# A change to a kernel

A Trainium2 kernel in raw Bass. Each change is traced through the code before it is run; then its result is given, and at the end why.

## The inputs

The reference program's inputs, by name, type and shape:

~~~text
x: float32 [1250, 1024]
src: int32 [21250]
dst: int32 [21250]
edge_weight: float32 [21250]
L0_gnn_bias: float32 [1024]
L0_ffn_enc_W: float32 [1024, 256]
L0_ffn_enc_b: float32 [256]
L0_ffn_s2c_W: float32 [256, 64]
L0_ffn_s2c_b: float32 [64]
L0_ffn_rW1: float32 [64, 64]
L0_ffn_rb1: float32 [64]
L0_ffn_rW2: float32 [64, 8]
L0_ffn_rb2: float32 [8]
L0_ffn_We1: float32 [8, 64, 128]
L0_ffn_be1: float32 [8, 128]
L0_ffn_We2: float32 [8, 128, 64]
L0_ffn_be2: float32 [8, 64]
L0_ffn_c2s_W: float32 [64, 256]
L0_ffn_c2s_b: float32 [256]
L0_ffn_dec_W: float32 [256, 1024]
L0_ffn_dec_b: float32 [1024]
L0_ffn_ln_g: float32 [1024]
L0_ffn_ln_b: float32 [1024]
L1_gnn_W: float32 [1024, 1024]
L1_gnn_b: float32 [1024]
L1_ffn_w_gate: float32 [384, 1024]
L1_ffn_w_up: float32 [384, 1024]
L1_ffn_w_down: float32 [1024, 384]
~~~

## The kernel

This version passes the check below. Parts that the changes do not touch are left out, as marked.

~~~python
from contextlib import ExitStack
import concourse.bass as bass
import numpy as np
from concourse import mybir
F32 = mybir.dt.float32
F32R = mybir.dt.float32r
BF16 = mybir.dt.bfloat16
F16 = mybir.dt.float16
U16 = mybir.dt.uint16
U32 = mybir.dt.uint32
I32 = mybir.dt.int32
ALU = mybir.AluOpType
ACT = mybir.ActivationFunctionType
AX = mybir.AxisListType
RMAX = bass.bass_isa.ReduceOp.max
N = 1250
D = 1024
E = 21250
P = 125
TILES = N // P
PAIRS = TILES // 2
ET = E // P
EH = ET // 2
WIN = 32
BLOCKS = 40
# ... lines 26 to 32 stand in the diff
QI = 384
QC = QI // 128
PAIR = 2 * P
EPS = 1e-5
X3_STEPS = 5
LAYER0 = ("gnn_bias", "ffn_enc_W", "ffn_enc_b", "ffn_s2c_W", "ffn_s2c_b", "ffn_rW1", "ffn_rb1", "ffn_rW2",
          "ffn_rb2", "ffn_We1", "ffn_be1", "ffn_We2", "ffn_be2", "ffn_c2s_W", "ffn_c2s_b", "ffn_dec_W",
          "ffn_dec_b", "ffn_ln_g", "ffn_ln_b")
STEPS = 15
MAGIC = 12582912.0
class Link:
    def __init__(self, eng, sem, base=0):
        self.eng, self.sem, self.base, self.n = eng, sem, base, 0
    def __call__(self, ins):
        self.step(ins)
        self.wait()
    def step(self, ins):
        ins.then_inc(self.sem, 1)
        self.n += 1
    def wait(self):
        self.eng.wait_ge(self.sem, self.base + self.n)
def sb(nc, ctx, name, shape, dt=F32):
    return ctx.enter_context(nc.sbuf_tensor(name, shape, dt))
def psum(nc, ctx, name, shape, dt=F32):
    return ctx.enter_context(nc.psum_tensor(name, shape, dt))
def sems(nc, ctx, *names):
    return [ctx.enter_context(nc.semaphore(n)) for n in names]
def build_matrices(nc, src, dst, weight, x, X, ident, WT, CT, dinv, deg_dram):
    with ExitStack() as ctx:
# ... lines 62 to 69 stand in the diff
        first_i = sb(nc, ctx, "first_i", [EH, BLOCKS + 4], I32)
        first = sb(nc, ctx, "first", [EH, BLOCKS + 4])
        ends = sb(nc, ctx, "ends", [EH, 4])
        touch = sb(nc, ctx, "touch", [EH, 2, BLOCKS])
        marks = sb(nc, ctx, "marks", [EH, 4, BLOCKS])
# ... lines 75 to 82 stand in the diff
        counts = sb(nc, ctx, "counts", [128, 2, N])
        deg = sb(nc, ctx, "deg", [P, TILES])
        mhalf = sb(nc, ctx, "mhalf", [P, TILES])
        held = sb(nc, ctx, "held", [1, 4])
# ... lines 87 to 96 stand in the diff
        dve_link, pool_link = sems(nc, ctx, "dve_link", "pool_link")
        weights_in = sems(nc, ctx, "weights_in")[0]
        def chunk_pairs(eng, body):
# ... lines 100 to 105 stand in the diff
            for tile, ap in ((dst_i, dst), (src_i, src)):
                sp.dma_start(tile[:, :, :], ap.rearrange("(h q k) -> q h k", h=2, k=P)).then_inc(edges_in, 16)
            sp.dma_start(rows[:, 2], weight.rearrange("(h q k) -> q h k", h=2, k=P)).then_inc(edges_in, 16)
            copied, summed, read = (sp.alloc_register(n) for n in ("copied", "summed", "read"))
            for register, value in ((copied, 3), (summed, 1), (read, 3)):
                sp.reg_mov(register, value)
            def body(g, with_w, last):
                for par in range(2):
                    for q in range(4):
                        sp.wait_ge(block_copied, copied)
                        if q == 0:
                            sp.wait_ge(w_summed, summed)
                            sp.wait_ge(turned, read)
                        lanes = slice(32 * q, 32 * q + 32)
                        sp.dma_start(counts[lanes, par], block_out[0:32, q]).then_inc(moved[par][q], 16)
                        if with_w:
                            for k in range(3):
                                sp.dma_start(parts[lanes, par, k], block_out[32 * k + 32:32 * k + 64, q, 0:D]
                                             ).then_inc(moved[par][q], 16)
                        sp.reg_add(copied, copied, 1)
                        if q == 3:
                            sp.reg_add(summed, summed, 1)
                            sp.reg_add(read, read, 3)
            chunk_pairs(sp, body)
            sp.dma_start(deg_dram.rearrange("(b p) -> p b", p=WIN), degrees[0:32, :],
                         allow_slow_non_contiguous=True).then_inc(deg_out, 16)
            sp.wait_ge(deg_out, 16)
            sp.dma_start(deg[:, :], deg_dram[0:N].rearrange("(t p) -> p t", p=P),
                         allow_slow_non_contiguous=True).then_inc(deg_in, 16)
            sp.wait_ge(deg_in, 16)
        @block.gpsimd
        def _(pool):
            pool.memset(ident[:, :], 0.0).then_inc(pool_link, 1)
            pool.wait_ge(pool_link, 1)
            pool.affine_select(out=ident[:, :], in_=ident[:, :], compare_op=ALU.not_equal, fill=1.0, base=0,
                               pattern=[[-1, 128]], channel_multiplier=1).then_inc(ident_ready, 1)
            pool.iota(iota_i[:, :], [[1, BLOCKS * WIN]], base=0, channel_multiplier=0).then_inc(iota_ready, 1)
            pool.iota(first_i[:, 0:BLOCKS], [[WIN, BLOCKS]], base=0, channel_multiplier=0).then_inc(iota_ready, 1)
            pool.iota(first_i[:, BLOCKS:BLOCKS + 2], [[EH, 2]], base=1, channel_multiplier=1).then_inc(iota_ready, 1)
            pool.iota(first_i[:, BLOCKS + 2:], [[-EH, 2]], base=ET, channel_multiplier=-1).then_inc(iota_ready, 1)
            pool.memset(mhalf[:, :], -0.5).then_inc(iota_ready, 1)
            pool.wait_ge(marks_ready, 1)
            pool.partition_all_reduce(most[:, :, :], marks[:, :, :], EH, RMAX).then_inc(most_ready, 1)
            def hold(k):
                pool.tensor_tensor(held[:, k:k + 1], mhalf[0:1, 0:1], mhalf[0:1, 0:1], ALU.add)
            with pool.Fori(0, WCH // 2) as g:
                for par in range(2):
                    for q in range(4):
                        pool.wait_ge(moved[par][q], 64 * g + 64)
                    hold(2 * par)
                    c = 2 * g + par
                    out = WT[:, bass.ds(c, 1), :].rearrange("p a d -> p (a d)")
                    pool.tensor_tensor(out, parts[:, par, 0], parts[:, par, 1], ALU.add).then_inc(loop_link, 1)
                    pool.wait_ge(loop_link, c + 1)
                    hold(2 * par + 1)
                    pool.tensor_tensor(out, out, parts[:, par, 2], ALU.add).then_inc(w_summed, 1)
            pool.wait_ge(deg_in, 16)
            pool.tensor_scalar(deg[:, :], deg[:, :], 1.0, None, ALU.add).then_inc(pool_link, 1)
            pool.wait_ge(pool_link, 2)
            pool.wait_ge(iota_ready, 5)
            pool.tensor_tensor(dinv[:, :], deg[:, :], mhalf[:, :], ALU.pow).then_inc(dinv_ready, 1)
        @block.vector
        def _(dve):
            link = Link(dve, dve_link)
            dve.wait_ge(edges_in, 48)
            dve.tensor_copy(rows[:, 0], dst_i[:, :, :]).then_inc(rows_ready, 1)
            dve.tensor_copy(rows[:, 1], src_i[:, :, :]).then_inc(rows_ready, 1)
            dve.wait_ge(iota_ready, 4)
            dve.tensor_copy(iota_h[:, :], iota_i[:, :]).then_inc(dve_link, 1)
            link.n += 1
            dve.wait_ge(rows_ready, 1)
            link(dve.tensor_reduce(ends[:, 0:2], rows[:, 0], AX.X, ALU.min))
            link(dve.tensor_reduce(ends[:, 2:4], rows[:, 0], AX.X, ALU.max))
            link(dve.tensor_copy(first[:, :], first_i[:, :]))
            link(dve.tensor_scalar(ends[:, 0:2], ends[:, 0:2], -float(WIN), None, ALU.add))
            for h in range(2):
                link(dve.tensor_scalar(touch[:, h], first[:, 0:BLOCKS], ends[:, h:h + 1], None, ALU.is_gt))
                link(dve.scalar_tensor_tensor(touch[:, h], first[:, 0:BLOCKS], ends[:, 2 + h:3 + h], touch[:, h],
                                              ALU.is_le, ALU.mult))
                link(dve.tensor_scalar(marks[:, h], touch[:, h], first[:, BLOCKS + h:BLOCKS + h + 1], None,
                                       ALU.mult))
                ins = dve.tensor_scalar(marks[:, 2 + h], touch[:, h], first[:, BLOCKS + 2 + h:BLOCKS + 3 + h],
                                        None, ALU.mult)
                if h == 0:
# ... lines 190 to 200 stand in the diff
            dve.wait_ge(most_ready, 1)
# ... lines 202 to 233 stand in the diff
                ins = dve.tensor_tensor(CT[0:P, j, P * j:P * j + P], CT[0:P, j, P * j:P * j + P], ident[0:P, 0:P], ALU.add)
            ins.then_inc(diag_ready, 1)
# ... lines 236 to 242 stand in the diff
            pe.wait_ge(edges_in, 48)
            pe.wait_ge(rows_ready, 2)
            pe.wait_ge(ident_ready, 1)
            for k in range(3):
                for h in range(2):
# ... lines 248 to 281 stand in the diff
                for k in range(3):
                    pe.wait_ge(evacuated, 6 * g + 3 * par + k + 1)
                    for j in range(4 * k, min(4 * k + 4, TILES)):
                        ins = pe.transpose(TP[(k + par) % 2][0:P, 128 * (j % 4):128 * (j % 4) + 128],
                                           counts[:, par, P * j:P * j + P], ident[:, :])
                    ins.then_inc(turned, 1)
            def body(g, with_w, last):
                got = 64 * g + 64 if with_w else 64 * g + 16
                for k in (2, 3, 4, 5):
                    build(g, k)
                turn(g, 0, got)
                for k in (6, 7) + (() if last else (8, 9)):
                    build(g, k)
                turn(g, 1, got)
            build(0, 0)
            build(0, 1)
            chunk_pairs(pe, body)
        @block.scalar
        def _(act):
            for t in range(TILES):
                act.dma_start(X[:, t], x[P * t:P * t + P, :]).then_inc(x_in, 16)
            def copy(g, k, last_pair=False):
                b, q = 8 * g + k, k % 4
                act.wait_ge(block_built, b + 1)
                if k >= 8:
                    act.wait_ge(moved[1][q], 64 * g + 64)
                elif k >= 4:
                    act.wait_ge(moved[0][q], 64 * g + (64 if not last_pair else 16))
                act.activation(block_out[:, q], B[k % 2][:, 0:N], ACT.Copy,
                               accum_out=degrees[:, bass.ds(b, 1)]).then_inc(block_copied, 1)
            def evacuate(g, par):
                for k in range(3):
                    j, m = 4 * k, min(4, TILES - 4 * k)
                    act.wait_ge(turned, 6 * g + 3 * par + k + 7)
                    act.activation(CT[0:P, j:j + m, bass.ds(128 * (2 * g + par), 128)],
                                   TP[(k + par) % 2][0:P, 0:128 * m].rearrange("p (j d) -> p j d", j=m),
                                   ACT.Copy).then_inc(evacuated, 1)
            def body(g, with_w, last):
                for k in (2, 3, 4, 5):
                    copy(g, k, last)
                evacuate(g, 0)
                for k in (6, 7) + (() if last else (8, 9)):
                    copy(g, k, last)
                evacuate(g, 1)
            copy(0, 0)
            copy(0, 1)
            chunk_pairs(act, body)
            act.wait_ge(x_in, 16 * TILES)
def wait_at(eng, sem, value, carrier):
    eng.wait_ge(sem, value)
    if not isinstance(value, int):
        eng.nop(nofuse=True)
class Steps:
    def __init__(self, eng, sem, base, carrier):
        self.eng, self.sem, self.base, self.carrier, self.n = eng, sem, base, carrier, 0
    def __call__(self, ins):
        ins.then_inc(self.sem, 1)
        self.n += 1
        wait_at(self.eng, self.sem, self.base + self.n, self.carrier)
def tile_of(X, i):
    return X[:, bass.ds(i, 1), :].rearrange("p a d -> p (a d)")
def layer0(nc, weights, X, ident, WT, scale4, shift4, dinv):
    (bias0, enc_W, enc_b, s2c_W, s2c_b, rW1, rb1, rW2, rb2, We1, be1, We2, be2, c2s_W, c2s_b,
     dec_W, dec_b, ln_g, ln_b) = weights
    with ExitStack() as ctx:
        encW = sb(nc, ctx, "encW", [128, KD, H1])
        decW = sb(nc, ctx, "decW", [128, 2, D])
        s2cW = sb(nc, ctx, "s2cW", [128, 2, M1])
        rW1s = sb(nc, ctx, "rW1s", [M1, M1])
        rW2s = sb(nc, ctx, "rW2s", [M1, EX])
        We1s = sb(nc, ctx, "We1s", [M1, EX, 128])
        We2s = sb(nc, ctx, "We2s", [128, EX, M1])
        c2sW = sb(nc, ctx, "c2sW", [M1, H1])
        encb = sb(nc, ctx, "encb", [128, 2])
        s2cb = sb(nc, ctx, "s2cb", [M1, 1])
        rb1s = sb(nc, ctx, "rb1s", [M1, 1])
        be1s = sb(nc, ctx, "be1s", [128, EX])
        c2sb = sb(nc, ctx, "c2sb", [128, 2])
        rb2r = sb(nc, ctx, "rb2r", [P, EX])
        be2r = sb(nc, ctx, "be2r", [P, EX * M1])
# ... lines 362 to 410 left out
        def pairs(eng, prologue, body):
            prologue()
            with eng.Fori(0, LAST) as p:
# ... lines 414 to 419 left out
        def _(sp):
# ... lines 421 to 424 left out
            def row(v, n):
                return v.rearrange("(a n) -> a n", a=1).broadcast_to([P, n])
# ... lines 427 to 448 left out
        def _(pe):
            hold = pe.alloc_register("pe_hold0")
            pe.reg_mov(hold, 0)
            for free, n in ((tr_free, 2), (y_free, 2), (dec_free, 2), (f_done[0], 1), (f_done[1], 1), (f_ready, 12)):
                pe.sem_inc(free, n)
            def turn(p, k):
                xn = (xn1, xn2)[k - 1]
                wait_at(pe, xn_ready[k - 1], p + 1, hold)
                for j in range(4):
                    wait_at(pe, tr_free, fill(p, k) + j + 1, hold)
                    for c in range(2):
                        for s in range(2):
                            at, f = PAIR * c + P * s, 128 * (2 * j + c)
                            ins = pe.transpose(TR[j % 2][:, at:at + P], xn[:, s, f:f + 128], ident[0:P, 0:P])
# ... lines 463 to 550 left out
        def _(act):
            hold = act.alloc_register("act_hold0")
            act.reg_mov(hold, 0)
# ... lines 554 to 567 left out
            def body(p, n):
# ... lines 569 to 594 left out
                for part in range(4):
                    wait_at(act, dec_free, 4 * p + part + 3, hold)
                    at = dec[:, part // 2, 512 * (part % 2):512 * (part % 2) + 512]
                    act.activation(at, at, ACT.Sigmoid).then_inc(dec_done, 1)
            pairs(act, prologue, body)
        @block.gpsimd
        def _(pool):
            hold = pool.alloc_register("pool_hold0")
            pool.reg_mov(hold, 0)
# ... lines 604 to 610 left out
            def first_norms(p):
                for k, vector, added in ((1, bias0r, x_biased), (2, lnbr, x_shifted)):
                    inverse_root(p, k).then_inc(rstd_ready[k - 1], 1)
                    wait_at(pool, xn_ready[k - 1], p + 1, hold)
                    for s in range(2):
                        t = tile_of(X, 2 * p + s)
                        ins = pool.tensor_tensor(t, t, vector[:, :], ALU.add)
                    ins.then_inc(added, 1)
            def body(p, n):
# ... lines 620 to 623 left out
                for s in range(2):
                    ins = pool.tensor_tensor(dec[:, s, :], dec[:, s, :], lngr[:, :], ALU.mult)
                ins.then_inc(gained, 1)
                inverse_root(p, 4).then_inc(pool_steps, 1)
                pool.tensor_scalar(nmean[:, :], mv[:, 3, :, 0], -1.0, None, ALU.mult).then_inc(pool_steps, 1)
                wait_at(pool, pool_steps, 3 * p + 2, hold)
                pool.tensor_tensor(scale4[:, bass.ds(2 * p, 2)], rstd[:, 3], dinv[:, bass.ds(2 * p, 2)], ALU.mult
                                   ).then_inc(pool_steps, 1)
                wait_at(pool, pool_steps, 3 * p + 3, hold)
                pool.tensor_tensor(shift4[:, bass.ds(2 * p, 2)], nmean[:, :], scale4[:, bass.ds(2 * p, 2)], ALU.mult
# ... lines 634 to 636 left out
        def _(dve):
            hold = dve.alloc_register("dve_hold0")
            dve.reg_mov(hold, 0)
# ... lines 640 to 644 left out
            def norm(step, p, k, rows):
# ... lines 646 to 653 left out
                dve.tensor_scalar(veps[:, k], mv[:, k, :, 1], EPS, None, ALU.add).then_inc(var_ready[k], 1)
            def apply(p, k, s, out, rows):
                return dve.tensor_scalar(out, rows, mv[:, k - 1, s, 0:1], rstd[:, k - 1, s:s + 1],
                                         ALU.subtract, ALU.mult)
# ... lines 658 to 666 left out
            def add_gnn(p, part):
# ... lines 668 to 672 left out
                return dve.tensor_tensor(t, Y[half][0:P, :], t, ALU.add).then_inc(y_free, 1)
# ... lines 674 to 685 left out
            def body(p, n):
# ... lines 687 to 692 left out
                dve.tensor_tensor(logits[:, :, :], f[0:P, 0:2 * EX].rearrange("p (s e) -> p s e", s=2),
                                  rb2r[:, :].unsqueeze(1).broadcast_to([P, 2, EX]), ALU.add).then_inc(f_done[1], 1)
# ... lines 695 to 701 left out
                dve.tensor_tensor(lead[:, :, 0], top8[:, :, 0], top8[:, :, 1], ALU.subtract)
                dve.tensor_tensor(lead[:, :, 1], top8[:, :, 1], top8[:, :, 0], ALU.subtract).then_inc(lead_ready, 1)
                step(dve.tensor_copy(top_f[:, :, :], top_i[:, :, :]))
                wait_at(dve, share_ready, p + 1, hold)
                for s in range(2):
                    for out, k in ((first, 0), (gates, 1)):
                        ins = dve.tensor_scalar(out[:, s], iota8[:, :], top_f[:, s, k:k + 1], share[:, s, k:k + 1],
                                                ALU.is_equal, ALU.mult)
                step(ins)
                step(dve.tensor_tensor(gates[:, :, :], gates[:, :, :], first[:, :, :], ALU.add))
                for s in range(2):
                    f = computed(p, 8 + s)
                    ins = dve.tensor_tensor(mixed[:, s], f[0:P, :], be2r[:, :], ALU.add).then_inc(f_done[s], 1)
                wait_at(dve, f_done[0], 6 * p + 4 + 2, hold)
                wait_at(dve, f_done[1], 6 * p + 4 + 2, hold)
                for s in range(2):
                    m = mixed[:, s].rearrange("p (e m) -> p e m", e=EX)
                    ins = dve.tensor_tensor(m, m, gates[:, s].unsqueeze(2).broadcast_to([P, EX, M1]), ALU.mult)
                step(ins)
                for s in range(2):
                    dve.tensor_reduce(moe[:, s], mixed[:, s].rearrange("p (e m) -> p m e", e=EX), AX.X, ALU.add
# ... lines 723 to 731 left out
                for part in range(4):
                    s, half = part // 2, part % 2
                    wait_at(dve, dec_ready, 4 * p + part + 1, hold)
                    dve.tensor_tensor(dec[:, s, 512 * half:512 * half + 512], DP[half][0:P, :],
                                      decbr[:, 512 * half:512 * half + 512], ALU.add).then_inc(dec_free, 1)
# ... lines 737 to 744 left out
                for s in range(2):
                    t = tile_of(X, 2 * p + s)
                    ins = dve.tensor_tensor(t, t, dec[:, s, :], ALU.add)
# ... lines 748 to 753 left out
def dequantise(dve, step, w, blocks, largest, scale, inverse):
    of_block = [128, blocks, 32]
    step(dve.tensor_reduce(largest, w, AX.X, ALU.max, apply_absolute_value=True))
    step(dve.tensor_scalar(scale, largest, 1.0 / 7.0, 1e-12, ALU.mult, ALU.max))
    step(dve.reciprocal(inverse, scale))
    step(dve.tensor_tensor(w, w, inverse.unsqueeze(2).broadcast_to(of_block), ALU.mult))
    step(dve.tensor_scalar(w, w, MAGIC, None, ALU.add))
    step(dve.tensor_scalar(w, w, -MAGIC, 7.0, ALU.add, ALU.min))
    step(dve.tensor_tensor(w, w, scale.unsqueeze(2).broadcast_to(of_block), ALU.mult))
def aggregate(nc, X, CT, W1, AG, scale4, shift4, w_layer1, w_gate, w_up):
    with ExitStack() as ctx:
        CTf = sb(nc, ctx, "CTf", [P, TILES, N])
# ... lines 766 to 783 left out
        def _(pool):
            for i in range(0, 2):
                ins = pool.tensor_copy(CTf[:, i, :], CT[0:P, i, 0:N])
            ins.then_inc(counts_ready, 1)
        @block.scalar
        def _(act):
            hold = None
            for i in range(2, 6):
                ins = act.activation(CTf[:, i, :], CT[0:P, i, 0:N], ACT.Copy)
            ins.then_inc(counts_ready, 1)
            with act.Fori(0, KD // 2) as g:
                for par in range(2):
                    f = 2 * g + par
                    wait_at(act, agg_ready, f + 3, hold)
                    act.activation(AG[:, bass.ds(f, 1), :].rearrange("p a n -> p (a n)"), A[par][:, 0:N], ACT.Copy
                                   ).then_inc(agg_done, 1)
        @block.vector
        def _(dve):
            hold = None
            def stage(f, par):
                x = X[:, :, bass.ds(128 * f, 128)]
                wait_at(dve, agg_ready, f + 1, hold)
                dve.tensor_tensor(staged[:, par], x, scale4[:, :].unsqueeze(2).broadcast_to([P, TILES, 128]),
                                  ALU.mult).then_inc(shifts, 1)
                wait_at(dve, shifts, f + 1, hold)
                dve.tensor_tensor(staged[:, par], staged[:, par],
                                  shift4[:, :].unsqueeze(2).broadcast_to([P, TILES, 128]), ALU.add
                                  ).then_inc(staged_ready, 1)
            for i in range(6, TILES):
                ins = dve.tensor_copy(CTf[:, i, :], CT[0:P, i, 0:N])
            ins.then_inc(counts_ready, 1)
            with dve.Fori(0, KD // 2) as g:
# ... lines 816 to 823 left out
        def _(pe):
            hold = None
            pe.sem_inc(agg_ready, 2)
            pe.sem_inc(agg_done, 2)
            pe.wait_ge(counts_ready, 3)
            with pe.Fori(0, KD // 2) as g:
                for par in range(2):
# ... lines 831 to 833 left out
                    for i in range(TILES):
                        for at in range(0, N, 512):
                            size = min(512, N - at)
                            ins = pe.matmul(A[par][:, at:at + size], staged[:, par, i, :], CTf[:, i, at:at + size],
                                            start=(i == 0), stop=(i == TILES - 1))
                    ins.then_inc(agg_ready, 1)
def layer1_gnn(nc, X, CT, W1, AG, ident, guT, wdT, dinv, scale5, shift5, largest, bias1, w_down):
    with ExitStack() as ctx:
# ... lines 842 to 863 left out
        def _(sp):
            sp.dma_start(wd[:, :, :], w_down.rearrange("(c p) k -> p c k", p=128)).then_inc(wd_in, 16)
            sp.dma_start(biasr[:, :], bias1.rearrange("(a n) -> a n", a=1).broadcast_to([P, D])).then_inc(bias_in, 16)
# ... lines 867 to 869 left out
        def _(pool):
# ... lines 871 to 873 left out
            def copy(i, s):
                pool.tensor_copy(agT[:, s], AG[:, :, bass.ds(P * i, P)]).then_inc(copied, 1)
            copy(0, 0)
            copy(1, 1)
            with pool.Fori(0, PAIRS) as g:
                wait_at(pool, var_ready, g + 1, None)
                pool.tensor_tensor(rstd[:, :], veps[:, :], mhalf[:, :], ALU.pow).then_inc(rstd_ready, 1)
                pool.tensor_scalar(nmean[:, :], mv[:, :, 0], -1.0, None, ALU.mult).then_inc(pool_steps, 1)
                wait_at(pool, pool_steps, 2 * g + 1, None)
                pool.tensor_copy(scale5[:, bass.ds(2 * g, 2)], rstd[:, :])
                pool.tensor_tensor(shift5[:, bass.ds(2 * g, 2)], nmean[:, :], rstd[:, :], ALU.mult
# ... lines 885 to 890 left out
        def _(pe):
            pe.sem_inc(tw_done, 2)
            pe.sem_inc(z_free, 4)
# ... lines 894 to 911 left out
            with pe.Fori(0, PAIRS) as g:
# ... lines 913 to 939 left out
        def _(dve):
            dve.wait_ge(wd_in, 16)
            step = Steps(dve, quant_steps, 0, None)
            for c in range(KD):
                dequantise(dve, step, wd[:, c].rearrange("p (b k) -> p b k", k=32), 12, wbig[:, 0], wbig[:, 1],
                           wbig[:, 2])
                dve.sem_inc(wd_ready, 1)
            dve.wait_ge(bias_in, 16)
            dve.wait_ge(zeroed, 2)
            with dve.Fori(0, PAIRS) as g:
                step = Steps(dve, x3_steps, X3_STEPS * g, None)
                for s in range(2):
                    for half in range(2):
                        part = 2 * s + half
                        wait_at(dve, z_ready, 4 * g + part + 1, None)
                        at = slice(512 * half, 512 * half + 512)
                        dve.scalar_tensor_tensor(z[:, s, at], Z[part][0:P, :], dinv[:, bass.ds(2 * g + s, 1)],
                                                 biasr[:, at], ALU.mult, ALU.add).then_inc(z_free, 1)
                wait_at(dve, z_free, 4 * g + 8, None)
                for s in range(2):
                    t = tile_of(X, 2 * g + s)
                    ins = dve.scalar_tensor_tensor(t, z[:, s], 0.0, t, ALU.max, ALU.add)
# ... lines 962 to 969 left out
                dve.tensor_scalar(veps[:, :], mv[:, :, 1], EPS, None, ALU.add).then_inc(var_ready, 1)
                wait_at(dve, rstd_ready, g + 1, None)
                for s in range(2):
                    ins = dve.tensor_scalar(z[:, s], tile_of(X, 2 * g + s), mv[:, s, 0:1], rstd[:, s:s + 1],
                                            ALU.subtract, ALU.mult)
                step(ins)
                ins = dve.tensor_reduce(largest[0:P, bass.ds(2 * g, 2)], z[:, :, :], AX.X, ALU.max,
# ... lines 977 to 980 left out
def quantised_ffn(nc, X, AG, guT, wdT, ident, scale5, shift5, largest, out):
    with ExitStack() as ctx:
# ... lines 983 to 988 left out
        coef = sb(nc, ctx, "coef5", [P, 2, TILES])
# ... lines 990 to 994 left out
        (steps, reduced, q_ready, tq_ready, tq_done, h_ready, h_done, sig_in, sig_out, down_ready, oq_ready,
         o_ready, o_done, stored, loop_steps, coef_ready, found) = sems(
            nc, ctx, "steps6", "reduced", "q_ready", "tq_ready", "tq_done", "h_ready6", "h_done", "sig_in",
            "sig_out", "down_ready", "oq_ready", "o_ready", "o_done", "stored", "loop_steps", "coef_ready", "found")
        G, U = AG[:, 0:QC], AG[:, QC:2 * QC]
        S = AG[:, 2 * QC:2 * QC + 2]
        block = ctx.enter_context(nc.Block())
        def scales(dve, step, a, n, factor=None):
            step(dve.tensor_scalar(sc[:, a:a + n], red[:, a:a + n], 1.0 / 32767.0, 1e-12, ALU.mult, ALU.max))
# ... lines 1004 to 1010 left out
        def _(dve):
# ... lines 1012 to 1015 left out
            for k, c in ((0, scale5), (1, shift5)):
                ins = dve.tensor_scalar(coef[:, k], c[:, :], sc[0:P, 8:9], None, ALU.mult)
            ins.then_inc(coef_ready, 1)
            dve.wait_ge(coef_ready, 1)
            with dve.Fori(0, PAIRS) as g:
                wait_at(dve, tq_ready, 4 * g + 4, None)
                lstep = Steps(dve, loop_steps, 2 * g, None)
                for s in range(2):
                    ins = dve.tensor_scalar(q[:, s], tile_of(X, 2 * g + s), coef[:, 0, bass.ds(2 * g + s, 1)],
                                            coef[:, 1, bass.ds(2 * g + s, 1)], ALU.mult, ALU.add)
                lstep(ins)
                for s in range(2):
                    ins = dve.tensor_scalar(q[:, s], q[:, s], MAGIC, None, ALU.add)
                lstep(ins)
                dve.tensor_scalar(q[:, :, :].rearrange("p s d -> p (s d)"), q[:, :, :].rearrange("p s d -> p (s d)"),
                                  -MAGIC, 32767.0, ALU.add, ALU.min).then_inc(q_ready, 1)
                wait_at(dve, h_done, 3 * g + 3 + 3, None)
                dve.tensor_reduce(big2[:, :, bass.ds(g, 1)],
                                  AG[:, 0:2 * QC, bass.ds(PAIR * g, PAIR)].rearrange("p (a m) n -> p a m n", a=2),
# ... lines 1035 to 1039 left out
            for c in range(QC):
                step(dve.tensor_scalar(G[:, c], G[:, c], sc[:, 9:10], MAGIC, ALU.mult, ALU.add))
                step(dve.tensor_scalar(G[:, c], G[:, c], -MAGIC, 32767.0, ALU.add, ALU.min))
                dve.tensor_scalar(G[:, c], G[:, c], sc[:, 1:2], None, ALU.mult).then_inc(sig_in, 1)
            for c in range(QC):
                step(dve.tensor_scalar(U[:, c], U[:, c], sc[:, 10:11], MAGIC, ALU.mult, ALU.add))
                step(dve.tensor_scalar(U[:, c], U[:, c], -MAGIC, 32767.0, ALU.add, ALU.min))
            for c in range(QC):
                dve.wait_ge(sig_out, c + 1)
                s = S[:, c % 2]
                step(dve.tensor_scalar(s, s, 65536.0, MAGIC, ALU.mult, ALU.add))
                step(dve.tensor_scalar(s, s, -MAGIC, 65535.0, ALU.add, ALU.min))
                dve.wait_ge(sig_in, QC)
                dve.scalar_tensor_tensor(G[:, c], s, 1.0 / 65536.0, G[:, c], ALU.mult, ALU.mult).then_inc(oq_ready, 1)
# ... lines 1054 to 1058 left out
            step(dve.tensor_tensor(sc[:, 5:6], sc[:, 3:4], sc[:, 2:3], ALU.mult))
            for c in range(QC):
                step(dve.tensor_scalar(G[:, c], G[:, c], sc[:, 11:12], MAGIC, ALU.mult, ALU.add))
                step(dve.tensor_scalar(G[:, c], G[:, c], -MAGIC, 32767.0, ALU.add, ALU.min))
                step(dve.tensor_tensor(G[:, c], G[:, c], U[:, c], ALU.mult))
                step(dve.tensor_reduce(big3[:, 1, c:c + 1], G[:, c], AX.X, ALU.max, apply_absolute_value=True))
            step(dve.tensor_reduce(big[:, 5:6], big3[:, 1], AX.X, ALU.max))
            dve.tensor_tensor(big[:, 4:5], big[:, 5:6], sc[:, 5:6], ALU.mult).then_inc(found, 1)
            dve.wait_ge(reduced, 4)
            scales(dve, step, 4, 1)
            step(dve.tensor_tensor(sc[:, 6:7], sc[:, 5:6], sc[:, 12:13], ALU.mult))
            with dve.Fori(0, PAIRS) as g:
                lstep = Steps(dve, loop_steps, 2 * PAIRS + g, None)
                lstep(dve.tensor_scalar(oq[:, 0], G[:, :, bass.ds(PAIR * g, PAIR)], sc[:, 6:7], MAGIC,
                                        ALU.mult, ALU.add))
                wait_at(dve, o_ready, 4 * g + 4, None)
                dve.tensor_scalar(oq[:, 1], oq[:, 0], -MAGIC, 32767.0, ALU.add, ALU.min).then_inc(oq_ready, 1)
                for part in range(4):
# ... lines 1077 to 1079 left out
                    dve.scalar_tensor_tensor(t, O[half][0:P, :], sc[0:P, 4:5], t, ALU.mult, ALU.add).then_inc(o_done, 1)
        @block.scalar
        def _(act):
            act.wait_ge(coef_ready, 1)
            with act.Fori(0, PAIRS) as g:
# ... lines 1085 to 1090 left out
                for j in range(QC):
                    wait_at(act, h_ready, 3 * g + j + 1 + 3, None)
                    act.activation(AG[:, 2 * j:2 * j + 2, bass.ds(PAIR * g, PAIR)],
# ... lines 1094 to 1101 left out
        def _(pe):
            for free, n in ((tq_done, 2), (tq_ready, 4), (h_done, 3), (h_ready, 3), (o_done, 2), (o_ready, 4)):
                pe.sem_inc(free, n)
            with pe.Fori(0, PAIRS) as g:
                wait_at(pe, q_ready, g + 1, None)
                for j in range(4):
                    wait_at(pe, tq_done, 4 * g + j + 1, None)
                    for c in range(2):
                        for s in range(2):
                            at, f = PAIR * c + P * s, 128 * (2 * j + c)
                            ins = pe.transpose(TQ[j % 2][:, at:at + P], q[:, s, f:f + 128], ident[0:P, 0:P])
# ... lines 1113 to 1122 left out
            with pe.Fori(0, PAIRS) as g:
# ... lines 1124 to 1132 left out
        def _(sp):
            with sp.Fori(0, PAIRS) as g:
                for s in range(2):
                    sp.wait_ge(o_done, 4 * g + 2 * s + 2 + 2)
                    sp.nop(nofuse=True)
                    sp.dma_start(out.rearrange("(t p) d -> p t d", p=P)[:, bass.ds(2 * g + s, 1), :],
                                 X[:, bass.ds(2 * g + s, 1), :]).then_inc(stored, 16)
            sp.wait_ge(stored, 16 * TILES)
def program(nc, a, out):
    with ExitStack() as top:
        ident = sb(nc, top, "ident", [128, 128])
        X = sb(nc, top, "X", [P, TILES, D])
        CT = sb(nc, top, "CT", [128, TILES, BLOCKS * WIN], U16)
# ... lines 1146 to 1149 left out
        deg_dram = nc.dram_tensor("deg_dram", (BLOCKS * WIN,), F32).ap()
        build_matrices(nc, a["src"], a["dst"], a["edge_weight"], a["x"], X, ident, WT, CT, dinv, deg_dram)
        layer0(nc, [a["L0_" + n] for n in LAYER0], X, ident, WT, scale4, shift4, dinv)
        AG = sb(nc, top, "AG", [128, KD, N])
# ... lines 1154 to 1159 left out
def kernel(**inputs):
# ... lines 1161 to 1166 left out
    out = nc.dram_tensor("out", (N, D), F32, kind="ExternalOutput").ap()
# ... lines 1168 to 1170 left out
~~~

## The check

Each version is built for the chip and then run in the instruction-level simulator with its race detector on. The run must end, and the outputs must be finite and agree with the reference within bounds. A version can fail by a data race, a semaphore race, a deadlock, NaN or inf, wrong values, a read of memory that it has not written, or a refusal by the build. The simulator fills memory that was never written with NaN and refuses most reads of bytes that still belong to an earlier tile.

## Change 1, to the kernel above

~~~diff
--- before.py
+++ after.py
@@ -26,7 +26,8 @@
 CHUNKS = 10
 WCH = D // 128
 KD = D // 128
-RING = 4
+ENDS = 4
+MIDDLE = 2
 H1 = 256
 M1 = 64
 EX = 8
@@ -62,8 +63,9 @@
         dst_i = sb(nc, ctx, "dst_i", [EH, 2, P], I32)
         src_i = sb(nc, ctx, "src_i", [EH, 2, P], I32)
         rows = sb(nc, ctx, "rows", [EH, 3, 2, P])
-        cols = sb(nc, ctx, "cols", [P, 3, ET])
-        coef = sb(nc, ctx, "coef", [P, ET, 4], BF16)
+        record = sb(nc, ctx, "record", [P, ET, 4])
+        coef = record[:, :, :].bitcast(BF16)[:, :, 4:8]
+        weights = sb(nc, ctx, "weights", [P, ET])
         rest = sb(nc, ctx, "rest", [P, 2, ET])
         iota_i = sb(nc, ctx, "iota_i", [P, BLOCKS * WIN], I32)
         iota_h = sb(nc, ctx, "iota_h", [P, BLOCKS * WIN], F16)
@@ -75,8 +77,8 @@
         most = sb(nc, ctx, "most", [EH, 4, BLOCKS])
         span = sb(nc, ctx, "span", [1, 2, BLOCKS])
         table = sb(nc, ctx, "table", [1, 2, BLOCKS], I32)
-        left = sb(nc, ctx, "left", [P, RING, 128], BF16)
-        right = sb(nc, ctx, "right", [P, RING, N], BF16)
+        left = sb(nc, ctx, "left", [P, ENDS + MIDDLE, 128], BF16)
+        right = sb(nc, ctx, "right", [P, ENDS + MIDDLE, N], BF16)
         block_out = sb(nc, ctx, "block_out", [128, 4, N])
         degrees = sb(nc, ctx, "degrees", [128, BLOCKS])
         parts = sb(nc, ctx, "parts", [128, 2, 3, D])
@@ -87,10 +89,11 @@
         B = [psum(nc, ctx, f"B{i}", [128, 3 * 512]) for i in range(2)]
         TP = [psum(nc, ctx, f"TP{i}", [128, 512]) for i in range(2)]
         (edges_in, rows_ready, iota_ready, ident_ready, cols_turned, cols_ready, coef_ready, marks_ready,
-         most_ready, table_ready, slot_free, pair_ready, block_built, block_copied, w_summed,
+         most_ready, table_ready, front_free, middle_free, back_free, front_ready, middle_ready, back_ready, block_built, block_copied, w_summed,
          turned, evacuated, loop_link, deg_out, deg_in, dinv_ready, x_in, diag_ready) = sems(
             nc, ctx, "edges_in", "rows_ready", "iota_ready", "ident_ready", "cols_turned", "cols_ready",
-            "coef_ready", "marks_ready", "most_ready", "table_ready", "slot_free", "pair_ready",
+            "coef_ready", "marks_ready", "most_ready", "table_ready", "front_free", "middle_free", "back_free",
+            "front_ready", "middle_ready", "back_ready",
             "block_built", "block_copied", "w_summed", "turned", "evacuated", "loop_link",
             "deg_out", "deg_in", "dinv_ready", "x_in", "diag_ready")
         moved = [sems(nc, ctx, *(f"moved{par}{q}" for q in range(4))) for par in range(2)]
@@ -100,6 +103,9 @@
             with eng.Fori(0, WCH // 2) as g:
                 body(g, True, False)
             body(WCH // 2, False, True)
+        def block_range(eng, b):
+            return (eng.value_load(table[0:1, 0, bass.ds(b, 1)], min_val=0, max_val=ET - ENDS),
+                    eng.value_load(table[0:1, 1, bass.ds(b, 1)], min_val=ENDS, max_val=ET))
         block = ctx.enter_context(nc.Block())
         @block.sync
         def _(sp):
@@ -190,11 +196,13 @@
                     link(ins)
             ins.then_inc(marks_ready, 1)
             dve.wait_ge(cols_turned, 1)
-            dve.tensor_copy(cols[:, :, :].rearrange("p a t -> p (a t)"), TP[0][0:P, 0:3 * ET]).then_inc(cols_ready, 1)
-            dve.memset(coef[:, :, 0], 1.0)
+            dve.tensor_copy(weights[:, :], TP[0][0:P, 2 * ET:3 * ET]).then_inc(cols_ready, 1)
+            for k in range(2):
+                dve.tensor_copy(record[:, :, k], TP[0][0:P, k * ET:k * ET + ET]).then_inc(cols_ready, 1)
+            dve.memset(coef[:, :, 0], 1.0).then_inc(coef_ready, 1)
             dve.wait_ge(cols_ready, 1)
-            link(dve.tensor_copy(coef[:, :, 1], cols[:, 2]))
-            link(dve.tensor_tensor(rest[:, 0], cols[:, 2], coef[:, :, 1], ALU.subtract))
+            link(dve.tensor_copy(coef[:, :, 1], weights[:, :]))
+            link(dve.tensor_tensor(rest[:, 0], weights[:, :], coef[:, :, 1], ALU.subtract))
             link(dve.tensor_copy(coef[:, :, 2], rest[:, 0]))
             link(dve.tensor_tensor(rest[:, 1], rest[:, 0], coef[:, :, 2], ALU.subtract))
             dve.tensor_copy(coef[:, :, 3], rest[:, 1]).then_inc(coef_ready, 1)
@@ -202,32 +210,39 @@
             link(dve.tensor_tensor(span[:, 1], most[0:1, 0], most[0:1, 1], ALU.max))
             link(dve.tensor_tensor(span[:, 0], most[0:1, 2], most[0:1, 3], ALU.max))
             link(dve.tensor_scalar(span[:, 0], span[:, 0], -1.0, float(ET), ALU.mult, ALU.add))
-            link(dve.tensor_scalar(span[:, 0], span[:, 0], float(ET - 3), None, ALU.min))
-            link(dve.scalar_tensor_tensor(span[:, 1], span[:, 0], 3.0, span[:, 1], ALU.add, ALU.max))
+            link(dve.tensor_scalar(span[:, 0], span[:, 0], float(ET - ENDS), None, ALU.min))
+            link(dve.scalar_tensor_tensor(span[:, 1], span[:, 0], float(ENDS), span[:, 1], ALU.add, ALU.max))
             dve.tensor_copy(table[:, :, :], span[:, :, :]).then_inc(table_ready, 1)
             dve.wait_ge(table_ready, 1)
-            dve.wait_ge(coef_ready, 1)
-            done = dve.alloc_register("onehots_made")
-            dve.reg_mov(done, 0)
+            dve.wait_ge(coef_ready, 2)
+            dve.wait_ge(cols_ready, 3)
+            made = dve.alloc_register("middles_made")
+            dve.reg_mov(made, 0)
+            def one_hots(b, slot, t):
+                dve.scalar_tensor_tensor(
+                    left[:, slot, :].rearrange("p a (k d) -> p (a k) d", k=4),
+                    iota_h[:, bass.ds(WIN * b, WIN)].unsqueeze(1).broadcast_to([P, 4, WIN]),
+                    record[:, bass.ds(t, 1), 0:1].rearrange("p a k -> p (a k)"),
+                    coef[:, bass.ds(t, 1), :].rearrange("p a k -> p (a k)").unsqueeze(2).broadcast_to([P, 4, WIN]),
+                    ALU.is_equal, ALU.mult)
+                return dve.tensor_scalar(right[:, slot, :].rearrange("p a d -> p (a d)"), iota_h[:, 0:N],
+                                         record[:, bass.ds(t, 1), 1:2].rearrange("p a k -> p (a k)"), None,
+                                         ALU.is_equal)
             def body(g, with_w, last):
                 for k in range(8):
                     b = 8 * g + k
-                    lo = dve.value_load(table[0:1, 0, bass.ds(b, 1)], min_val=0, max_val=ET - 3)
-                    hi = dve.value_load(table[0:1, 1, bass.ds(b, 1)], min_val=3, max_val=ET)
-                    with dve.Fori(lo, hi) as t:
-                        n = dve.snap(done, min_val=0, max_val=BLOCKS * ET)
-                        slot = n % RING
-                        dve.wait_ge(slot_free, n + 1)
-                        dve.scalar_tensor_tensor(
-                            left[:, bass.ds(slot, 1), :].rearrange("p a (k d) -> p (a k) d", k=4),
-                            iota_h[:, bass.ds(WIN * b, WIN)].unsqueeze(1).broadcast_to([P, 4, WIN]),
-                            cols[:, 0, bass.ds(t, 1)],
-                            coef[:, bass.ds(t, 1), :].rearrange("p a k -> p (a k)").unsqueeze(2).broadcast_to([P, 4, WIN]),
-                            ALU.is_equal, ALU.mult)
-                        dve.tensor_scalar(right[:, bass.ds(slot, 1), :].rearrange("p a d -> p (a d)"),
-                                          iota_h[:, 0:N], cols[:, 1, bass.ds(t, 1)], None,
-                                          ALU.is_equal).then_inc(pair_ready, 1)
-                        dve.reg_add(done, done, 1)
+                    lo, hi = block_range(dve, b)
+                    dve.wait_ge(front_free, b + 1)
+                    one_hots(b, slice(0, 1), lo)
+                    one_hots(b, slice(1, 2), lo + 1).then_inc(front_ready, 1)
+                    with dve.Fori(lo + 2, hi - 2) as t:
+                        n = dve.snap(made, min_val=0, max_val=BLOCKS * ET)
+                        dve.wait_ge(middle_free, n + 1)
+                        one_hots(b, bass.ds(n % MIDDLE + ENDS, 1), t).then_inc(middle_ready, 1)
+                        dve.reg_add(made, made, 1)
+                    dve.wait_ge(back_free, b + 1)
+                    one_hots(b, slice(2, 3), hi - 2)
+                    one_hots(b, slice(3, 4), hi - 1).then_inc(back_ready, 1)
             chunk_pairs(dve, body)
             for j in range(TILES):
                 dve.wait_ge(evacuated, 3 * CHUNKS + 2)
@@ -236,7 +251,9 @@
             dve.wait_ge(diag_ready, 1)
         @block.tensor
         def _(pe):
-            pe.sem_inc(slot_free, RING)
+            pe.sem_inc(front_free, 1)
+            pe.sem_inc(middle_free, MIDDLE)
+            pe.sem_inc(back_free, 1)
             for free in (block_copied, evacuated, w_summed):
                 pe.sem_inc(free, 2)
             pe.sem_inc(turned, 6)
@@ -248,34 +265,34 @@
                     at = (2 * k + h) * EH
                     ins = pe.transpose(TP[0][0:P, at:at + EH], rows[:, k, h], ident[0:EH, 0:EH])
             ins.then_inc(cols_turned, 1)
-            pe.wait_ge(cols_ready, 1)
+            pe.wait_ge(cols_ready, 3)
             pe.wait_ge(table_ready, 1)
-            used = pe.alloc_register("onehots_used")
+            used = pe.alloc_register("middles_used")
             pe.reg_mov(used, 0)
-            def one_hot_products(out, start, stop):
-                n = pe.snap(used, min_val=0, max_val=BLOCKS * ET)
-                slot = n % RING
-                pe.wait_ge(pair_ready, n + 1)
-                lhs = left[:, bass.ds(slot, 1), :].rearrange("p a d -> p (a d)")
+            def products(out, slot, start=False, stop=False):
+                lhs = left[:, slot, :].rearrange("p a d -> p (a d)")
                 for at in range(0, N, 512):
                     size = min(512, N - at)
                     ins = pe.matmul(out[:, at:at + size], lhs,
-                                    right[:, bass.ds(slot, 1), at:at + size].rearrange("p a d -> p (a d)"),
-                                    start=start, stop=stop)
-                ins.then_inc(slot_free, 1)
-                if stop:
-                    pe.matmul(out[:, 1535:1536], coef[:, 0:32, :].rearrange("p t k -> p (t k)"),
-                              coef[:, 0, 0:1], start=True, stop=True).then_inc(block_built, 1)
-                pe.reg_add(used, used, 1)
+                                    right[:, slot, at:at + size].rearrange("p a d -> p (a d)"), start=start, stop=stop)
+                return ins
             def build(g, k):
-                b = 8 * g + k
+                b, out = 8 * g + k, B[k % 2]
+                lo, hi = block_range(pe, b)
                 pe.wait_ge(block_copied, b + 1)
-                lo = pe.value_load(table[0:1, 0, bass.ds(b, 1)], min_val=0, max_val=ET - 3)
-                hi = pe.value_load(table[0:1, 1, bass.ds(b, 1)], min_val=3, max_val=ET)
-                one_hot_products(B[k % 2], True, False)
-                with pe.Fori(lo + 1, hi - 1) as t:
-                    one_hot_products(B[k % 2], False, False)
-                one_hot_products(B[k % 2], False, True)
+                pe.wait_ge(front_ready, b + 1)
+                products(out, slice(0, 1), start=True)
+                products(out, slice(1, 2)).then_inc(front_free, 1)
+                with pe.Fori(lo + 2, hi - 2):
+                    n = pe.snap(used, min_val=0, max_val=BLOCKS * ET)
+                    pe.wait_ge(middle_ready, n + 1)
+                    products(out, bass.ds(n % MIDDLE + ENDS, 1)).then_inc(middle_free, 1)
+                    pe.reg_add(used, used, 1)
+                pe.wait_ge(back_ready, b + 1)
+                products(out, slice(2, 3))
+                products(out, slice(3, 4), stop=True).then_inc(back_free, 1)
+                pe.matmul(out[:, 1535:1536], left[:, 0, :], right[:, 0, 0:1], start=True, stop=True
+                          ).then_inc(block_built, 1)
             def turn(g, par, per):
                 for q in range(4):
                     pe.wait_ge(moved[par][q], per)
~~~

### Trace

1. The hunks in order.
   - Constants: `RING = 4` becomes `ENDS = 4`, `MIDDLE = 2`.
   - Buffers: `cols` and `coef` become `record` [P, ET, 4] fp32 with `coef` as a bitcast view of it, plus `weights` [P, ET].
   - `left` and `right` grow from 4 slots to 6.
   - Semaphores: `slot_free` and `pair_ready` become three free/ready pairs, for front, middle and back.
   - Helper `block_range` loads lo and hi.
   - DVE column preparation: one copy out of `TP[0]` becomes three; `coef_ready` now gets two increments.
   - Span clamps go from 3 to `ENDS`.
   - DVE one-hot loop: slots 0, 1 front, 4, 5 middle, 2, 3 back.
   - PE: initial credits, the wait on `cols_ready`, `products`, `build`, and the operands of the matmul into column 1535 of `B`.

2. Space. With P = 125 and ET = 170, the old `cols` + `coef` took 2040 + 1360 = 3400 bytes per partition. The new `record` + `weights` take 2720 + 680 = 3400. `left` gains 2 x 256 = 512 and `right` gains 2 x 2500 = 5000. The large printed tensors are X 40960, CT 25600, block_out 20000, parts 24576, counts 10000, right 15000, left 1536, iota_i 5120, iota_h 2560, rows 3000, dst_i and src_i 2000, record and weights 3400 and rest 1360: 155112 in all. The declaration of WT is left out. Its uses suggest 8 x 1024 fp32 = 32768, giving about 188000 with a few KB of small tensors still to add. The Trainium skill's SBUF page gives about 208 KiB usable, which is 212992. No refusal shows.

3. Does the bitcast overlap the index columns? `record[:, :, :].bitcast(BF16)[:, :, 4:8]` starts at bf16 element 4 of 8, which is byte 8. It covers fp32 words 2 and 3. Words 0 and 1 are written by `dve.tensor_copy(record[:, :, k], TP[0][0:P, k * ET:k * ET + ET])`: dst for k = 0, src for k = 1. All four words get a writer (memset for coef 0, copies for coef 1, 2 and 3). The element-aligned start is legal.

4. Preparation waits. `weights` is the first copy and gives `cols_ready` 1. The wait `dve.wait_ge(cols_ready, 1)` needs only `weights`. All three increments are from DVE, a strict FIFO queue, so value 1 means the `weights` copy. Later `dve.wait_ge(cols_ready, 3)` and `dve.wait_ge(coef_ready, 2)` cover the record columns, the memset and the last coefficient. The intermediate coefficients pass through `link`. PE reuses bank `TP[0]` only after `pe.wait_ge(cols_ready, 3)`, by which point all three reads of it are complete. Closed.

5. Clamps and trips. `span[0]` is at most ET - 4 = 166 and `span[1]` at least `span[0]` + 4. That matches `block_range`, max 166 and min 4. lo, lo+1, hi-2 and hi-1 are then distinct. With hi = lo + 4 the middle loop is `Fori(lo + 2, lo + 2)`, an empty range. The old version, with a span of at least 3 and `Fori(lo + 1, hi - 1)`, always made one trip or more. Does `Fori` with register bounds skip an empty range? No printed line shows it, and the Trainium skill does not say. If it ran once, chunk lo+2 would be counted twice on both engines, and the degrees would be wrong if that chunk holds edges of the block. Block 39 holds only nodes 1248 and 1249, so a short span is plausible if edges are sorted, but the order of the input is not printed either. Left open and given no weight.

6. Middle ring. Credits: `pe.sem_inc(middle_free, MIDDLE)` gives 2. DVE item n waits `middle_free >= n + 1`. For n = 0 the value 2 suffices, slot 4. For n = 1 it suffices too, slot 5. For n = 2 it needs 3, meaning PE has finished item 0 in slot 4. PE item n waits `middle_ready >= n + 1`. `made` and `used` both step once per trip over the same bounds. The increment in `products` sits on the last matmul, and matmuls complete in program order. Closed.

7. Back slots. `back_free` starts at 1 and DVE at block b waits for b + 1. Block 0 passes. Block 1 needs 2, which comes from `products(out, slice(3, 4), stop=True).then_inc(back_free, 1)` at block 0, after slots 2 and 3 were both read. The `back_ready` increment sits on the last DVE write of slot 3. Nothing else in `build` reads slots 2 or 3. Closed.

8. Front slots, products first. `front_free` starts at 1. At block 0 PE waits `front_ready >= 1`, reads slots 0 and 1, and the last matmul on slot 1 brings `front_free` to 2. DVE at block 1 runs `dve.wait_ge(front_free, b + 1)`, needing 2, then writes `left[:, 0]` and `right[:, 0]`. For the `products` reads this is sound.

9. The trailing matmul. At the end of `build` stands `pe.matmul(out[:, 1535:1536], left[:, 0, :], right[:, 0, 0:1], start=True, stop=True).then_inc(block_built, 1)`. It reads slot 0, a front slot. Has slot 0 already been given back? At block 0 the order on PE is:
   - slot 0 and 1 products, `front_free` 1 -> 2;
   - middle items;
   - wait `back_ready >= 1`;
   - products of slots 2 and 3;
   - read of `left[:, 0]` and `right[:, 0, 0:1]`.

   On DVE after the middle items: write slots 2 and 3, `back_ready` 1, load lo and hi of block 1, wait `front_free >= 2`, write slot 0. That wait was satisfied before the middle items. So once `back_ready` is 1, DVE may write slot 0 while PE is still on the six matmuls of slots 2 and 3, with the seventh, the slot 0 read, still ahead.

10. Does any other wait order them? Between back b and front b+1 DVE has only the two `value_load`s from `table` and the `front_free` wait. `block_built` is waited for in `copy` on ACT, and DVE waits for neither it nor `block_copied` in this loop. `back_free` is waited for only before slots 2 and 3 of block b+1, after slot 0 has been overwritten, and its increment also precedes the trailing matmul. `middle_free` comes later too. Nothing orders the read of slot 0 before the write. In the replaced code this matmul read `coef`, which no instruction rewrites after `coef_ready`, so no credit was needed.

11. A middle block, b = 20: `front_free` is 22 after the front products of 20, and DVE at 21 needs 22. Same gap. At the last, b = 39, there is no following front, so no conflict there. Every block from 0 to 38 has one. The value written to column 1535 is never read, since ACT reads `B[k % 2][:, 0:N]` with N = 1250, so the numbers would survive. The fault is the unordered access itself.

12. PSUM and the remaining places. The trailing `start=True` clears bits in the third bank of `B`, columns 1024 to 1535, but no further product of this block follows and the next one begins with `start=True`. The data in 1024 to 1249 stays. Deadlock: both engines go front, middle, back in the same block order, and each free credit is produced without waiting on a later DVE item. The one-hot operands are SBUF fp16, bf16 and fp32, with `[P, 1]` fp32 scalars. Closed.

13. Weighing. Steps 9 to 11 give a write by DVE to `left[:, 0]` and `right[:, 0]` against a PE read of them, unordered, from block 0 onwards. DVE starts that write right after `back_ready`, so the overlap is likely in time as well as in the dependency order. Only the empty loop of step 5 remains besides, uncertain and felt later, at the value comparison. The forecast is that the race detector reports a data race on slot 0 of the one-hot buffers.

Verdict before the run: it fails with a data race (chance of passing: 4 in 100).

### Result

The version failed with a data race.

~~~text
RaceCondition: Single-core race (core 0)
WRITE(left) without proper synchronization with prior op READ(left) which is PE instruction #22, but this WRITE is only synchronized with PE instructions through #12.
Prior Instruction I-3265 :  PE Matmult out=[dt.float32@B0_set+1535:[[1536, 128], [1, 1]]] in=[dt.bfloat16@right_set:[[7500, 125], [1, 1]], dt.bfloat16@left_set:[[768, 125], [1, 128]]] start_tensor_calc=True stop_tensor_calc=True tile_size=(128, 128) tile_position=(0, 0)  update:S[block_built]++1
Current Instruction I-510 : DVE TensorScalarPtr out=[dt.bfloat16@left_set:[[768, 125], [1, 128]]] in=[dt.float16@iota_h_set:R[DVE_tmp_515][[1280, 125], [0, 4], [1, 32]], dt.float32@record_set:R[DVE_tmp_521][[680, 125], [1, 1]], dt.bfloat16@record_set:R[DVE_tmp_529][[1360, 125], [1, 4], [0, 32]]] op0=AluOpType.is_equal reverse0=False op1=AluOpType.mult reverse1=False apply_transpose=False is_tensor_scalar_addr=False is_scalar_tensor_tensor=True is_tensor_tensor_scan=False negate_second_output=False 
~~~

## Trying a fix

Step 9 found it: the prior op is PE's matmul into `B0` column 1535 reading `left` slot 0, and the current op is DVE's slot 0 rewrite, synchronized only through PE #12, not #22. The repair must supply operands that are never rewritten; `coef` keeps the early `front_free`.

~~~diff
--- before.py
+++ after.py
@@ -292,5 +292,5 @@
                 products(out, slice(2, 3))
                 products(out, slice(3, 4), stop=True).then_inc(back_free, 1)
-                pe.matmul(out[:, 1535:1536], left[:, 0, :], right[:, 0, 0:1], start=True, stop=True
+                pe.matmul(out[:, 1535:1536], coef[:, 0:128, 0], coef[:, 0, 0:1], start=True, stop=True
                           ).then_inc(block_built, 1)
             def turn(g, par, per):
~~~

DVE finishes `coef` before it signals `front_ready`, and nothing rewrites it, so the last matmul needs no slot credit. It still has 128 bf16 columns and all 125 partitions, so the output shape is unchanged. The new risk is the weights' step of 8 elements in the bitcast view, which stays inside the row since ET is 170. An empty middle `Fori`, or another fault hidden behind the first, weighs more. A pass is likely. Chance of passing: 84 in 100.

The patched version passed the check.

The pass confirms that the closing matmul's slot read was the only fault the check stops at; the patched version was not run on a chip. The patch cures it: `coef` is filled before `front_ready` and never rewritten afterwards. It adds no wait and gives up nothing of the change, since the front slots still return early. Operands that are never rewritten are not the only repair, as the text before the run has it: a DVE wait before each front write for `block_built` of the block before would also order the accesses, but would hold the front writes back. The strided weights read of `coef` was accepted. No other slot read after its release is printed.

## Why change 1 failed

A slot may not be read again after the increment that gives it back, unless another wait orders that read before the next write: a wait on that increment orders DVE's next write only after the reads that came before it on PE. The rule follows from the code's semaphores. Before the change the closing matmul read `coef`, which nothing rewrites once filled, so it needed no credit.

On a chip the race exists, but it can only spoil column 1535, which ACT never reads (`B[k % 2][:, 0:N]`, N = 1250), so by the code the outputs are unharmed. Not run.

The trace in hindsight. The forecast was right; steps 9 and 10 decided it.

Step 9's "That wait was satisfied before the middle items" is true of PE's middle items but false of DVE's, where the step places it. Two middle credits and one back credit start free, so with two or fewer middle items DVE can reach the wait before PE has finished the front products. Only a third item (`middle_free` 3 in block 0) implies they are done. The missing order is unaffected.

Step 2 used a guessed size for WT, whose declaration is left out. Step 5's empty-loop doubt stays open: the patched version keeps those loops and passes, but no printed span shows a block with an empty range.

To carry over. When a fixed buffer is split into slots with their own free semaphores, list every read of each slot, including dummy matmuls that exist only to carry an increment, and check that none comes after the increment that frees it, unless another wait orders it before the next write.
